# A change to a kernel

A Trainium2 kernel in Tile for eight cores. Each change is traced through the code before it is run; then its result is given, and at the end why.

## The inputs

From the reference program:

~~~python
kernel_name = 'mk_seq_postln_d1_jaxref_r4_b1a3d0'
~~~

The reference program's inputs, by name, type and shape, before any split over the cores:

~~~text
L0_attn_x: bfloat16 [4, 2048, 256]
L0_attn_norm_w: bfloat16 [256]
L0_attn_in_proj_w: bfloat16 [1024, 256]
L0_attn_out_proj_w: bfloat16 [256, 512]
L0_attn_conv_w_f: bfloat16 [512, 1, 4]
L0_attn_conv_b_f: bfloat16 [512]
L0_attn_xproj_w_f: bfloat16 [48, 512]
L0_attn_dtproj_w_f: bfloat16 [512, 16]
L0_attn_dtproj_b_f: bfloat16 [512]
L0_attn_A_log_f: bfloat16 [512, 16]
L0_attn_D_f: bfloat16 [512]
L0_attn_conv_w_b: bfloat16 [512, 1, 4]
L0_attn_conv_b_b: bfloat16 [512]
L0_attn_xproj_w_b: bfloat16 [48, 512]
L0_attn_dtproj_w_b: bfloat16 [512, 16]
L0_attn_dtproj_b_b: bfloat16 [512]
L0_attn_A_log_b: bfloat16 [512, 16]
L0_attn_D_b: bfloat16 [512]
L0_ffn_gate_w: bfloat16 [10, 256]
L0_ffn_gate_b: bfloat16 [10]
L0_ffn_expert_w: bfloat16 [8, 256, 256]
L0_ffn_expert_b: bfloat16 [8, 256]
~~~

## The kernel

This version passes the check below.

~~~python
import concourse.bass as bass
import concourse.tile as tile
from concourse import mybir
F32 = mybir.dt.float32
BF = mybir.dt.bfloat16
HF = mybir.dt.float16
FR = mybir.dt.float32r
ALU = mybir.AluOpType
ACT = mybir.ActivationFunctionType
PSUM = bass.MemoryType.PSUM
DRAM = bass.MemoryType.DRAM
CH = [4, 4, 4, 4]
NC = len(CH)
C0 = [sum(CH[:i]) for i in range(NC)]
TM = max(CH) * 128
KM = max(CH)
NB = 16
G = 4
N = 16
EPS = 1e-5
def input_shard_spec():
    return {"L0_attn_x": (("core_a", "core_b"), None, None)}
def kernel(tc, ins, outs):
    from contextlib import ExitStack
    with ExitStack() as es:
        es.enter_context(tc.manual_schedule())
        _body(tc, ins, outs, es)
def _body(tc, ins, outs, es):
    nc = tc.nc
    V, S, P_, T_, Y = nc.vector, nc.scalar, nc.gpsimd, nc.tensor, nc.sync
    i_ = {k[len("L0_"):]: v for k, v in ins.items()}
    x = i_["attn_x"]
    out = outs[0]
    def pool(name, bufs=1, space=None):
        kw = {} if space is None else {"space": space}
        return es.enter_context(tc.tile_pool(name=name, bufs=bufs, **kw))
    wp = pool("w")
    cp = pool("c")
    tp = pool("t", 2)
    pb = pool("pb", 2, PSUM)
    py = pool("py", 2, PSUM)
    pm = pool("pm", 2, PSUM)
    dr = pool("dr", 1, DRAM)
    pid = nc.partition_id()
    dirv = pid % 2
    xb = [wp.tile([128, 256], BF, name=f"xb{j}") for j in range(NB)]
    def load_x(j):
        off = dirv * (128 * (15 - 2 * j)) + 128 * j
        Y.dma_start(out=xb[j][:], in_=x[0, bass.ds(off, 128), :])
    KW = 16 + 4 + 4 + 64 + 4 + 64
    wfb = wp.tile([128, 2, KW], BF, name="wfb")
    inw = [tp.tile([128, 4, 256], BF, name=f"inw{q}", tag="a", bufs=5) for q in range(2)]
    def load_small(eng, s, f, names):
        o = 0
        for nm, w in (("conv_w_", 16), ("conv_b_", 4), ("dtproj_b_", 4), ("A_log_", 64), ("D_", 4), ("dtproj_w_", 64)):
            src = i_["attn_" + nm + f]
            if nm in names:
                nd = len(src.shape)
                if nd == 3:
                    src = src.rearrange("(p g) a k -> p (g a k)", g=4)
                elif nd == 2:
                    src = src.rearrange("(p g) k -> p (g k)", g=4)
                else:
                    src = src.rearrange("(p g) -> p g", g=4)
                eng.dma_start(out=wfb[:, s, o:o + w], in_=src)
            o += w
    xpw = tp.tile([48, 2, 512], BF, name="xpw", tag="a", bufs=5)
    nw = wp.tile([128, 2], BF, name="nw")
    for s, f in enumerate("fb"):
        load_small(Y, s, f, ("conv_w_",))
    Y.dma_start(out=inw[0][:], in_=i_["attn_in_proj_w"][0:512, :].rearrange("(p g) c -> p g c", g=4))
    Y.dma_start(out=nw[:], in_=i_["attn_norm_w"].rearrange("(h p) -> p h", h=2))
    for j in range(CH[0]):
        load_x(j)
    for s, f in enumerate("fb"):
        Y.dma_start(out=xpw[:, s, :], in_=i_["attn_xproj_w_" + f][:, :])
    Y.dma_start(out=inw[1][:], in_=i_["attn_in_proj_w"][512:1024, :].rearrange("(p g) c -> p g c", g=4))
    opw = tp.tile([128, 2, 512], BF, name="opw", tag="a", bufs=5)
    gw = wp.tile([10, 256], BF, name="gw")
    gb = wp.tile([1, 10], BF, name="gb")
    eb = wp.tile([8, 256], BF, name="eb")
    ew = wp.tile([128, 2, 8, 256], BF, name="ew")
    zt = wp.tile([128, 512], HF, name="zt")
    dbd = dr.tile([KM, 128, 16, 128], HF, name="dbd")
    def late_loads0():
        for q in range(4):
            Y.dma_start(out=dbd[:, :, q * 4:q * 4 + 4, :].rearrange("k p n t -> p k (n t)"), in_=zt[:].unsqueeze(1).to_broadcast([128, KM, 512]))
    def late_loads():
        Y.dma_start(out=opw[:], in_=i_["attn_out_proj_w"].rearrange("(h p) d -> p h d", h=2))
        for j in range(CH[0], NB):
            load_x(j)
        Y.dma_start(out=gw[:], in_=i_["ffn_gate_w"][:, :])
        Y.dma_start(out=gb[:], in_=i_["ffn_gate_b"].rearrange("(a n) -> a n", a=1))
        Y.dma_start(out=eb[:], in_=i_["ffn_expert_b"][:, :])
        for h in range(2):
            Y.dma_start(out=ew[:, h], in_=i_["ffn_expert_w"][:, h * 128:(h + 1) * 128, :].rearrange("e p h -> p e h"))
    S.preload_act_table_set("natural_log_exp_and_others")
    epsT = wp.tile([128, 1], F32, name="epsT")
    V.memset(epsT[:], EPS)
    V.memset(zt[:], 0.0)
    onesw = wp.tile([128, 128], BF, name="onesw")
    V.memset(onesw[:], 1.0)
    I = wp.tile([128, 128], BF, name="I")
    J = wp.tile([128, 128], BF, name="J")
    P_.affine_select(out=I[:], in_=onesw[:], pattern=[[-1, 128]], compare_op=ALU.is_equal, fill=0.0, base=0, channel_multiplier=1)
    P_.affine_select(out=J[:], in_=onesw[:], pattern=[[1, 128]], compare_op=ALU.is_equal, fill=0.0, base=-127, channel_multiplier=1)
    for s, f in enumerate("fb"):
        load_small(P_, s, f, ("conv_b_", "dtproj_b_"))
    for s, f in enumerate("fb"):
        load_small(P_, s, f, ("A_log_", "D_", "dtproj_w_"))
    for q in range(14):
        wm = pm.tile([128, 512], F32, name="m")
        T_.matmul(wm[:], lhsT=zt[:, 0:128], rhs=zt[:], start=True, stop=True)
    tab = wp.tile([128, 8], F32, name="tab")
    V.memset(tab[:], 0.0)
    V.memset(tab[:, 1::2], 1.0)
    dsel = wp.tile([128, 2], F32, name="dsel")
    V.tensor_copy(dsel[:, 1:2], tab[:, bass.ds(pid, 1)])
    V.tensor_scalar(out=dsel[:, 0:1], in0=dsel[:, 1:2], scalar1=-1.0, scalar2=1.0, op0=ALU.mult, op1=ALU.add)
    def select(dst, a, b, tmp):
        n = a.shape[0]
        V.tensor_scalar(out=tmp, in0=a, scalar1=dsel[:n, 0:1], scalar2=None, op0=ALU.mult)
        V.scalar_tensor_tensor(out=dst, in0=b, scalar=dsel[:n, 1:2], in1=tmp, op0=ALU.mult, op1=ALU.add)
    Pm = wp.tile([128, 128], BF, name="Pm")
    tmpP = wp.tile([128, 128], BF, name="tmpP")
    select(Pm[:], I[:], J[:], tmpP[:])
    ws = wp.tile([128, KW], F32, name="ws")
    tmpW = wp.tile([128, KW], F32, name="tmpW")
    select(ws[:, 0:16], wfb[:, 0, 0:16], wfb[:, 1, 0:16], tmpW[:, 0:16])
    cw = ws[:, 0:16]
    cb_ = ws[:, 16:20]
    db_ = ws[:, 20:24]
    Al = ws[:, 24:88]
    Dv = ws[:, 88:92]
    nwf = wp.tile([128, 2], F32, name="nwf")
    dcw = tp.tile([128, 4, 4, 128], BF, name="dcw", tag="h", bufs=3)
    for g in range(G):
        for k in range(4):
            if g == 3:
                S.activation(dcw[:, g, k, :], I[:], ACT.Copy, scale=cw[:, g * 4 + k:g * 4 + k + 1])
            else:
                V.tensor_scalar(out=dcw[:, g, k, :], in0=I[:], scalar1=cw[:, g * 4 + k:g * 4 + k + 1], scalar2=None, op0=ALU.mult)
    V.tensor_copy(nwf[:], nw[:])
    xps = wp.tile([48, 512], BF, name="xps")
    tmpX = wp.tile([48, 512], BF, name="tmpX")
    A = wp.tile([128, 64], F32, name="A")
    wsb = wp.tile([128, 64], BF, name="wsb")
    xpT = wp.tile([128, 4, 64], BF, name="xpT")
    dtT = wp.tile([16, 4, 128], BF, name="dtT")
    cwt = wp.tile([128, 2, 4, 4, 128], HF, name="cwt")
    IR = wp.tile([128, 128], FR, name="IR")
    JR = wp.tile([128, 128], FR, name="JR")
    P2 = wp.tile([128, 128], BF, name="P2")
    dD = wp.tile([128, 4, 128], BF, name="dD")
    zw = wp.tile([128, 2, 4, 128], HF, name="zw")
    opT = wp.tile([128, 4, 256], FR, name="opT")
    gT = wp.tile([128, 2, 10], BF, name="gT")
    def w_conv():
        for g in range(G):
            for h in range(2):
                ps = pm.tile([128, 4, 128], F32, name="m")
                T_.matmul(ps[:], lhsT=inw[0][:, g, h * 128:(h + 1) * 128], rhs=dcw[:, g], start=True, stop=True)
                if h:
                    S.activation(cwt[:, h, :, g, :], ps[:], ACT.Copy, scale=nwf[:, h:h + 1])
                else:
                    V.tensor_scalar(out=cwt[:, h, :, g, :], in0=ps[:], scalar1=nwf[:, h:h + 1], scalar2=None, op0=ALU.mult)
    def w_x():
        select(xps[:], xpw[:, 0, :], xpw[:, 1, :], tmpX[:])
        select(ws[:, 24:KW], wfb[:, 0, 24:KW], wfb[:, 1, 24:KW], tmpW[:, 24:KW])
        V.tensor_copy(wsb[:], ws[:, 92:156])
        V.memset(xpT[:], 0.0)
        psx = pm.tile([128, 4, 64], F32, name="m")
        xv = xps[:].rearrange("e (p g) -> e g p", g=4)
        for g in range(G):
            T_.matmul(psx[:, g, 0:48], lhsT=xv[:, g, :], rhs=I[0:48, 0:48], start=True, stop=True)
        V.tensor_copy(xpT[:, :, 0:16], psx[:, :, 0:16])
        V.tensor_copy(xpT[:, :, 32:64], psx[:, :, 16:48])
        psd = pm.tile([16, 4, 128], F32, name="m")
        for g in range(G):
            T_.matmul(psd[:, g, :], lhsT=wsb[:, g * 16:(g + 1) * 16], rhs=I[:], start=True, stop=True)
        V.tensor_copy(dtT[:], psd[:])
        S.activation(A[:], Al, ACT.Exp)
        V.tensor_scalar(out=A[:], in0=A[:], scalar1=-1.0, scalar2=-1e-24, op0=ALU.mult, op1=ALU.min)
        for g in range(G):
            V.tensor_scalar(out=dD[:, g, :], in0=I[:], scalar1=Dv[:, g:g + 1], scalar2=None, op0=ALU.mult)
        V.tensor_copy(IR[:], I[:])
    def late_weights():
        for h in range(2):
            ps = pm.tile([128, 4, 128], F32, name="m")
            for g in range(G):
                T_.matmul(ps[:, g, :], lhsT=inw[1][:, g, h * 128:(h + 1) * 128], rhs=I[:], start=True, stop=True)
            S.activation(zw[:, h], ps[:], ACT.Copy, scale=nwf[:, h:h + 1])
            yield 0.5
    def late_weights2():
        ov = opw[:].rearrange("p h (q g) -> p h g q", g=4)
        for gg in range(2):
            ps = pm.tile([128, 2, 256], F32, name="m")
            for k in range(2):
                for h in range(2):
                    T_.matmul(ps[:, k, h * 128:(h + 1) * 128], lhsT=ov[:, h, gg * 2 + k, :], rhs=I[:], start=True, stop=True)
            S.activation(opT[:, gg * 2:gg * 2 + 2, :], ps[:], ACT.Copy, scale=0.5)
            yield 0.5
        ps = pm.tile([128, 2, 10], F32, name="m")
        for h in range(2):
            T_.matmul(ps[:, h, :], lhsT=gw[:, h * 128:(h + 1) * 128], rhs=I[0:10, 0:10], start=True, stop=True)
        S.activation(gT[:], ps[:], ACT.Copy)
        S.activation(P2[:], Pm[:], ACT.Copy, scale=2.0)
        S.activation(JR[:], J[:], ACT.Copy)
        yield 0.5
    st = [dict() for _ in range(NC)]
    state = wp.tile([128, G, N], F32, name="state")
    dec2 = [wp.tile([128, G, N], F32, name=f"dec{q}") for q in range(2)]
    ent = wp.tile([128, G, N], FR, name="ent")
    xtail = wp.tile([128, 2, 3], HF, name="xtail")
    V.memset(xtail[:], 0.0)
    def lnexp():
        S.preload_act_table_set("natural_log_exp_and_others")
    def rstd(dst, var, scale, tmp):
        S.activation(tmp, var, ACT.Ln, bias=epsT[:], scale=scale)
        S.activation(dst, tmp, ACT.Exp, scale=-0.5)
    def rms(c):
        nb = CH[c]
        T = nb * 128
        d = st[c]
        ss = tp.tile([128, 8], F32, name="ss")
        sq = tp.tile([128, 256], BF, name="sq", bufs=1)
        for k in range(nb):
            S.activation(sq[:], xb[C0[c] + k][:], ACT.Square, accum_out=ss[:, k:k + 1])
            if k % 2:
                yield 0.3
        rs = tp.tile([128, 8], F32, name="rs")
        rstd(rs[:, :nb], ss[:, :nb], 1.0 / 256, tp.tile([128, 8], F32, name="rt")[:, :nb])
        xss = []
        for k in range(nb):
            xs = tp.tile([128, 256], HF, name="xs", bufs=4)
            xss.append(xs)
            if c == 0:
                V.tensor_scalar(out=xs[:], in0=xb[C0[c] + k][:], scalar1=rs[:, k:k + 1], scalar2=None, op0=ALU.mult)
            else:
                S.activation(xs[:], xb[C0[c] + k][:], ACT.Copy, scale=rs[:, k:k + 1])
        yield 1.2
        xn = d["xn"] = tp.tile([128, 2, 3 + TM], HF, name="xn", bufs=1)
        S.activation(xn[:, :, 0:3], xtail[:], ACT.Copy)
        pss = []
        for k0 in range(0, nb, 2):
            ps = pm.tile([128, 2, 2, 128], F32, name="m")
            pss.append(ps)
            for k in range(2):
                for h in range(2):
                    T_.matmul(ps[:, h, k, :], lhsT=xss[k0 + k][:, h * 128:(h + 1) * 128], rhs=Pm[:], start=True, stop=True)
            yield 0.3
        yield 0.7
        for k0 in range(0, nb, 2):
            S.activation(xn[:, :, 3 + k0 * 128:3 + (k0 + 2) * 128].rearrange("p h (k t) -> p h k t", k=2), pss[k0 // 2][:], ACT.Copy)
        if c + 1 < NC:
            S.activation(xtail[:], xn[:, :, T:T + 3], ACT.Copy)
        yield 1.0
    def conv_mm(c, g):
        T = CH[c] * 128
        xn = st[c]["xn"]
        ps = pm.tile([128, 512], F32, name="m")
        q = 0
        for k in range(4):
            for h in range(2):
                T_.matmul(ps[:, :T], lhsT=cwt[:, h, k, g, :], rhs=xn[:, h, k:k + T], start=(q == 0), stop=(q == 7))
                q += 1
                if q == 4:
                    yield 0.55
        return ps
    def conv0():
        for g in range(G):
            m = conv_mm(0, g)
            ps = None
            while ps is None:
                try:
                    next(m)
                except StopIteration as e:
                    ps = e.value
            xc = tp.tile([128, TM], HF, name="xc", bufs=8)
            st[0].setdefault("xc", []).append(xc)
            S.activation(xc[:], ps[:], ACT.Silu, bias=cb_[:, g:g + 1])
    def z_mm(c, g):
        T = CH[c] * 128
        xn = st[c]["xn"]
        ps = pm.tile([128, 512], F32, name="m")
        for h in range(2):
            T_.matmul(ps[:, :T], lhsT=zw[:, h, g, :], rhs=xn[:, h, 3:3 + T], start=(h == 0), stop=(h == 1))
        sz = tp.tile([128, TM], HF, name="sz", bufs=8)
        st[c].setdefault("sz", []).append(sz)
        return sz, ps
    def conv_z(c):
        xcs = []
        if c:
            prev = None
            for g in range(G):
                ps = yield from conv_mm(c, g)
                if prev is not None:
                    S.activation(prev[0][:], prev[1][:], ACT.Copy)
                xc = tp.tile([128, TM], HF, name="xc", bufs=8)
                xcs.append(xc)
                prev = (xc, ps)
                yield 0.55
            S.activation(prev[0][:], prev[1][:], ACT.Copy)
        zs = []
        for g in range(G):
            sz, ps = z_mm(c, g)
            yield 0.45
            if g < 2:
                S.activation(sz[:], ps[:], ACT.Copy)
                ps = sz
            zs.append((sz, ps))
        yield 0.4
        for sz, ps in zs[2:]:
            S.activation(sz[:], ps[:], ACT.Silu)
        for g, xc in enumerate(xcs):
            S.activation(xc[:], xc[:], ACT.Silu, bias=cb_[:, g:g + 1])
        for sz, ps in zs[:2]:
            S.activation(sz[:], ps[:], ACT.Silu)
        if c:
            st[c]["xc"] = xcs
        lnexp()
        yield (3.2 if c < 2 or C0[c - 2] >= 8 else 1.0)
    def xproj(c):
        nb = CH[c]
        T = nb * 128
        d = st[c]
        xd = d["xd"] = tp.tile([64, TM], HF, name="xd")
        ps = pm.tile([64, 512], F32, name="m")
        for g in range(G):
            T_.matmul(ps[:, :T], lhsT=xpT[:, g, :], rhs=d["xc"][g][:, :T], start=(g == 0), stop=(g == G - 1))
        yield 0.8
        S.activation(xd[:, :T], ps[:, :T], ACT.Copy)
        yield 0.8
        cd = dr.tile([16, TM], HF, name=f"cd{c}")
        Y.dma_start(out=cd[:, :T], in_=xd[48:64, :T])
        d["cd"] = cd
        d["cbp"] = []
        d["db"] = []
        if c == 0:
            for n in range(0, N, 2):
                load_c(c, n)
            d["db"] = [cp.tile([128, KM, 4, 128], HF, name=f"db{q}") for q in range(2)]
            bt = d["bt"] = tp.tile([128, 8, 16], F32, name="bt", bufs=1)
            ps = pm.tile([128, 8, 64], F32, name="m")
            for k in range(nb):
                T_.matmul(ps[:, k, :], lhsT=xd[:, k * 128:(k + 1) * 128], rhs=I[0:64, 0:64], start=True, stop=True)
            V.tensor_copy(bt[:, :nb, :], ps[:, :nb, 32:48])
        if True:
            base = dbd[:]
            for k in range(nb):
                dst = bass.AP(tensor=base.tensor, offset=base.offset + k * 128 * 2048, ap=[[128, 16], [2049, 128]])
                Y.dma_start(out=dst, in_=xd[32:48, k * 128:(k + 1) * 128])
        if c == 0:
            for q in range(2, 4):
                load_b(c, q)
        yield 0.2
    def load_c(c, n):
        T = CH[c] * 128
        d = st[c]
        cbt = cp.tile([128, 2, TM], HF, name=f"cb{n}")
        Y.dma_start(out=cbt[:, :, :T], in_=d["cd"][n:n + 2, :T].partition_broadcast(128))
        d["cbp"].append(cbt)
    def load_b(c, q):
        nb = CH[c]
        t = cp.tile([128, KM, 4, 128], HF, name=f"db{q}")
        Y.dma_start(out=t[:, :nb], in_=dbd[:nb, :, q * 4:q * 4 + 4, :].rearrange("k p n t -> p k n t"))
        st[c]["db"].append(t)
    def bdiag0(c, n):
        d = st[c]
        bt = d["bt"]
        t = d["db"][n // 4]
        nb = CH[c]
        if n >= 8:
            return
        if n % 4 != 3:
            for k in range(nb):
                V.tensor_scalar(out=t[:, k, n % 4, :], in0=I[:], scalar1=bt[:, k, n:n + 1], scalar2=None, op0=ALU.mult)
        else:
            P_.affine_select(out=t[:, :nb, n % 4, :], in_=bt[:, :nb, n:n + 1].to_broadcast([128, nb, 128]),
                             pattern=[[0, nb], [-1, 128]], compare_op=ALU.is_equal, fill=0.0, base=0, channel_multiplier=1)
    def a0(c):
        if c:
            for g in range(G):
                S.activation(dec2[c % 2][:, g, :], A[:, g * 16:(g + 1) * 16], ACT.Exp, scale=st[c]["dl"][g][:, 0:1])
    def dt_mm(c, g):
        dl = tp.tile([128, TM], F32, name="dl", bufs=8)
        st[c].setdefault("dl", []).append(dl)
        ps = pm.tile([128, 512], F32, name="m")
        T_.matmul(ps[:], lhsT=dtT[:, g, :], rhs=st[c]["xd"][0:16, :], start=True, stop=True)
        return ps
    def ut(c, g):
        nb = CH[c]
        T = nb * 128
        d = st[c]
        u = tp.tile([128, TM], BF, name="u")
        eng = V if c == 0 or g == 1 else P_
        eng.tensor_tensor(u[:, :T], d["dl"][g][:, :T], d["xc"][g][:, :T], ALU.mult)
        (V if c == 0 else P_).memset(d["dl"][g][:, 0:1], 1e28)
        yield 0.5
        ps = pm.tile([128, 8, 128], BF, name="m")
        for k in range(nb):
            T_.transpose(ps[:, k, :], u[:, k * 128:(k + 1) * 128], I[:])
        yield 0.5
        t = tp.tile([128, KM, 128], BF, name="ut", bufs=8)
        d.setdefault("ut", []).append(t)
        S.activation(t[:, :nb, :], ps[:, :nb, :], ACT.Copy)
        yield 0.5
    def prologue(c):
        yield from rms(c)
        yield from conv_z(c)
        if c >= 2 and C0[c - 2] < 8:
            yield from outproj(c - 2)
        yield from xproj(c)
        ps = []
        for g in range(G):
            p = dt_mm(c, g)
            yield 0.35
            if g < 2:
                S.activation(st[c]["dl"][g][:], p[:], ACT.Copy)
                p = st[c]["dl"][g]
            ps.append(p)
        yield 0.3
        for g in (2, 3, 0, 1):
            S.activation(st[c]["dl"][g][:], ps[g][:], ACT.Softplus, bias=db_[:, g:g + 1])
        lnexp()
        a0(c)
        yield 2.3
        yield from uts(c, [0, 1])
    def uts(c, gs):
        gens = [ut(c, g) for g in gs]
        for _ in range(3):
            for q in gens:
                next(q, None)
                yield 0.3
            yield 0.5
    groups = [list(range(8))]
    part = [None] * NB
    def gather(src, nblk, name, dt_):
        ev = dr.tile([8, 128, nblk, 256], dt_, name=name)
        with tc.collective(replica_groups=groups, shared_outs=[ev[:]], sems=1) as cc:
            (recv,) = cc.sems
            inc = cc.remote_dma_broadcast_einops(ev[:], src, remote_sem=recv, repeat="R p k f -> S R p k f")
            cc.wait_inc(recv, inc, acquire=[ev[:]])
        return ev
    def outproj(c):
        d = st[c]
        d["ev"] = []
        for k0 in range(0, CH[c], 2):
            pss = []
            for k in (k0, k0 + 1):
                ps = pm.tile([128, 256], F32, name="m")
                pss.append(ps)
                for g in range(G):
                    T_.matmul(ps[:], lhsT=d["yg"][g][:, k * 128:(k + 1) * 128], rhs=opT[:, g, :], start=(g == 0), stop=(g == G - 1))
                yield 0.5
            if k0 == 0:
                yield 1.2
            for ps in pss:
                snd = tp.tile([128, 1, 256], FR, name="snd", bufs=3)
                S.activation(snd[:, 0, :], ps[:], ACT.Copy)
                d["ev"].append(gather(snd[:].bitcast(F32), 1, f"ex{c}_{len(d['ev'])}", F32))
                yield 0.4
    def receive(c):
        sp = (pid + 1 - 2 * dirv).with_bounds(min_val=0, max_val=7, guaranteed_mod_val=0, out_of_modulus=1)
        for k in range(CH[c]):
            pt = wp.tile([128, 1, 256], FR, name=f"part{c}_{k}")
            Y.dma_start(out=pt[:].bitcast(F32), in_=st[c]["ev"][k][bass.ds(sp, 1)].rearrange("a p k f -> (a p) k f"))
            part[15 - (C0[c] + k)] = pt[:, 0, :]
        yield 0.2
    ob = {c: wp.tile([128, CH[c], 256], BF, name=f"ob{c}") for c in range(NC) if C0[c] >= 8}
    def op_mm(c, ps, k, gs, first, last, pre=False):
        d = st[c]
        j = C0[c] + k
        q = 0
        if first:
            T_.matmul(ps, lhsT=P2[:], rhs=xb[j][:], start=not pre, stop=False, skip_group_check=True)
            T_.matmul(ps, lhsT=JR[:], rhs=part[j], start=False, stop=False, skip_group_check=True)
        for g in gs:
            T_.matmul(ps, lhsT=d["yg"][g][:, k * 128:(k + 1) * 128], rhs=opT[:, g, :], start=False, stop=(last and g == gs[-1]), skip_group_check=True)
    def ln_apply(src, ps, ks, outs_, nm, tail):
        m = len(ps)
        s6 = tp.tile([128, 4, 6], F32, name="s6")
        mv = tp.tile([128, 4, 2], F32, name="mv")
        yield 0.8
        for q in range(m):
            V.bn_stats(s6[:, q, :], ps[q])
            V.bn_aggr(mv[:, q, :], s6[:, q, :])
        yield 0.8
        rs = tp.tile([128, 4], F32, name="rs4")
        rt = tp.tile([128, 4], F32, name="rt4")
        rstd(rs[:, :m], mv[:, :m, 1], 1.0, rt[:, :m])
        yield 0.8
        nm_ = tp.tile([128, 4], F32, name="nm4")
        V.scalar_tensor_tensor(out=nm_[:, :m], in0=mv[:, :m, 0], scalar=-1.0, in1=rs[:, :m], op0=ALU.mult, op1=ALU.mult)
        yield 0.8
        for q in range(m):
            if tail and q % 2:
                V.tensor_scalar(out=outs_[q], in0=ps[q], scalar1=rs[:, q:q + 1], scalar2=nm_[:, q:q + 1], op0=ALU.mult, op1=ALU.add)
            else:
                S.activation(outs_[q], ps[q], ACT.Identity, scale=rs[:, q:q + 1], bias=nm_[:, q:q + 1])
    def post(c, tail):
        d = st[c]
        nb = CH[c]
        x1 = tp.tile([128, KM, 256], HF, name="x1", bufs=1)
        xT = tp.tile([128, KM, 2, 128], HF, name="xT", bufs=1)
        pss = list(d.get("pss", []))
        for k0 in range(0, nb, 2):
            if tail:
                for k in range(2):
                    op_mm(c, pss[k0 // 2][:, k, :], k0 + k, [3], False, True)
            else:
                ps = pm.tile([128, 2, 256], F32, name="m")
                pss.append(ps)
                for k in range(2):
                    op_mm(c, ps[:, k, :], k0 + k, [0, 1, 2, 3], True, True)
            yield 0.7
        yield 0.7
        yield from ln_apply(None, [pss[k // 2][:, k % 2, :] for k in range(nb)], None, [x1[:, k, :] for k in range(nb)], "l1", tail)
        yield 0.7
        for k0 in range(0, nb, 2):
            pt = pm.tile([128, 2, 2, 128], F32, name="m")
            for k in range(2):
                for h in range(2):
                    T_.matmul(pt[:, k, h, :], lhsT=x1[:, k0 + k, h * 128:(h + 1) * 128], rhs=Pm[:], start=True, stop=True)
            yield 0.7
            if tail and k0:
                V.tensor_copy(xT[:, k0:k0 + 2], pt[:])
            else:
                S.activation(xT[:, k0:k0 + 2], pt[:], ACT.Copy)
        yield 0.7
        pl = pm.tile([128, KM, 16], F32, name="m")
        for k in range(nb):
            for h in range(2):
                T_.matmul(pl[:, k, 0:10], lhsT=xT[:, k, h, :], rhs=gT[:, h, :], start=(h == 0), stop=False)
            T_.matmul(pl[:, k, 0:10], lhsT=onesw[0:1, :], rhs=gb[:], start=False, stop=True)
        yield 0.7
        lg = tp.tile([128, KM, 10], F32, name="lg", bufs=1)
        S.activation(lg[:, :nb], pl[:, :nb, 0:10], ACT.Copy)
        yield 0.7
        yield 0.7
        m8 = tp.tile([128, KM, 8], F32, name="m8", bufs=1)
        for k in range(nb):
            V.max(m8[:, k, :], lg[:, k, :])
        ex = tp.tile([128, KM, 8], F32, name="ex", bufs=1)
        V.tensor_tensor(ex[:, :nb], lg[:, :nb, 0:8], m8[:, :nb, 0:1].to_broadcast([128, nb, 8]), ALU.subtract)
        w = tp.tile([128, KM, 8], F32, name="wr", bufs=1)
        V.tensor_tensor(w[:, :nb], lg[:, :nb, 0:8], m8[:, :nb, 1:2].to_broadcast([128, nb, 8]), ALU.is_ge)
        yield 0.7
        S.activation(ex[:, :nb], ex[:, :nb], ACT.Exp)
        yield 0.7
        yield 0.7
        V.tensor_tensor(w[:, :nb], w[:, :nb], ex[:, :nb], ALU.mult)
        den = tp.tile([128, KM, 1], F32, name="den", bufs=1)
        V.reduce_sum(den[:, :nb], w[:, :nb], axis=mybir.AxisListType.X)
        V.tensor_scalar(out=den[:, :nb], in0=den[:, :nb], scalar1=1e-37, scalar2=None, op0=ALU.max)
        V.reciprocal(den[:, :nb], den[:, :nb])
        V.tensor_tensor(w[:, :nb], w[:, :nb], den[:, :nb].to_broadcast([128, nb, 8]), ALU.mult)
        wb = tp.tile([128, KM, 8], BF, name="wb", bufs=1)
        V.tensor_copy(wb[:, :nb], w[:, :nb])
        yield 0.7
        pw = pm.tile([8, KM, 128], F32, name="m")
        for k in range(nb):
            T_.matmul(pw[:, k, :], lhsT=wb[:, k, :], rhs=I[:], start=True, stop=True)
        yield 0.7
        wT = tp.tile([8, KM, 128], BF, name="wT", bufs=1)
        S.activation(wT[:, :nb], pw[:, :nb], ACT.Copy)
        def accum(po, k, ts):
            T_.matmul(po, lhsT=wT[:, k, :], rhs=eb[:], start=True, stop=False, skip_group_check=True)
            for h in range(2):
                T_.matmul(po[:, h * 128:(h + 1) * 128], lhsT=xT[:, k, h, :], rhs=I[:], start=False, stop=False, skip_group_check=True)
            for e in range(8):
                T_.matmul(po, lhsT=I[:], rhs=ts[e][:], start=False, stop=(e == 7), skip_group_check=True)
        prev = None
        for k0 in range(0, nb, 2):
            m = min(2, nb - k0)
            tss = []
            for k in range(k0, k0 + m):
                ts = []
                for q in range(0, 4, 2 if tail else 1):
                    w2 = 2 if tail else 1
                    pe = (pb if tail else pm).tile([128, 2 * w2, 256], F32, name="b" if tail else "m")
                    for q2 in range(w2):
                        for h in range(2):
                            T_.matmul(pe[:, 2 * q2:2 * q2 + 2, :], lhsT=xT[:, k, h, :], rhs=ew[:, h, 2 * (q + q2):2 * (q + q2) + 2, :], start=(h == 0), stop=(h == 1))
                    for r_ in range(2 * w2):
                        t = tp.tile([128, 256], BF, name="ft", bufs=16)
                        ts.append(t)
                        e = 2 * q + r_
                        if tail and r_ % 2:
                            V.tensor_scalar(out=t[:], in0=pe[:, r_, :], scalar1=w[:, k, e:e + 1], scalar2=None, op0=ALU.mult)
                        else:
                            S.activation(t[:], pe[:, r_, :], ACT.Copy, scale=w[:, k, e:e + 1])
                    yield 0.55
                tss.append(ts)
            po = pm.tile([128, 2, 256], F32, name="m")
            for k in range(m):
                accum(po[:, k, :], k0 + k, tss[k])
            yield 0.7
            yield 0.7
            yield from ln_apply(None, [po[:, k, :] for k in range(m)], None, [ob[c][:, k0 + k, :] for k in range(m)], "l2", tail)
            yield 0.7
            if tail:
                yield from store(c, k0, m)
    def store(c, k0, nblk):
        b0 = C0[c] + k0
        ev = gather(ob[c][:, k0:k0 + nblk, :], nblk, f"og{c}_{k0}", BF)
        yield 5
        ev_ = ev[:]
        oa = out[:, :, :]
        L = 2048 * 256
        BK = 128 * 256
        for r in range(8):
            b = r // 2
            if r % 2 == 0:
                o0 = b * L + BK * b0
                src = ev[r]
            else:
                o0 = b * L + BK * (15 - b0 - nblk + 1)
                src = bass.AP(tensor=ev_.tensor, offset=ev_.offset + r * BK * nblk + 256 * (nblk - 1), ap=[[256 * nblk, 128], [-256, nblk], [1, 256]])
            r0 = (o0 - b * L) // 256
            Y.dma_start(out=out[b, r0:r0 + 128 * nblk, :].rearrange("(k p) f -> p k f", k=nblk), in_=src)
        yield 0.5
    def background(c):
        if c == 0:
            yield from uts(0, [1])
        yield from uts(c, [2, 3])
        if c == 0:
            yield from late_weights()
            yield from conv_z(0)
        own = c > 0 and C0[c - 1] >= 8
        if c + 1 < NC:
            yield from prologue(c + 1)
        if c == 0:
            yield from late_weights2()
        elif not own:
            yield from receive(c - 1)
        if own:
            while len(st[c - 1]["yg"]) < G:
                yield 0.5
            yield from post(c - 1, False)
            yield from store(c - 1, 0, CH[c - 1])
        if c == NC - 1:
            d = st[c]
            d["pss"] = []
            yield 0.5
            while len(d.get("yg", [])) < 3:
                yield 0.5
            for k0 in range(0, CH[c], 2):
                ps = pm.tile([128, 2, 256], F32, name="m")
                d["pss"].append(ps)
                T_.matmul(ps[:], lhsT=zt[:, 0:128], rhs=zt[:], start=True, stop=False, skip_group_check=True)
                for k in range(min(2, CH[c] - k0)):
                    op_mm(c, ps[:, k, :], k0 + k, [0, 1, 2], True, False, True)
                    yield 0.5
    items = [(c, g, n) for c in range(NC) for g in range(G) for n in range(0, N, 2)]
    LA = 4
    YD = 3
    at, bt_, yt_ = {}, {}, {}
    due = [0]
    bgs = [None] * NC
    def drain(c):
        if c >= 0 and bgs[c] is not None:
            for _ in bgs[c]:
                pass
    loads = []
    def emit_a(i):
        c, g, n = items[i]
        if g == 0 and n == 0 and c > 0:
            print("left a", c - 1, sum(1 for _ in bgs[c - 1]))
            for f, q in loads:
                f(c, q)
            loads.clear()
        a = tp.tile([128, 2, TM], F32, name="a", bufs=5)
        at[i] = a
        for j in range(2):
            S.activation(a[:, j, :], st[c]["dl"][g][:], ACT.Exp, scale=A[:, g * 16 + n + j:g * 16 + n + j + 1])
    def emit_b(i):
        c, g, n = items[i]
        d = st[c]
        if c == 0 and g == 0:
            bdiag0(c, n)
            bdiag0(c, n + 1)
        b = pb.tile([128, 2, 512], F32, name="b")
        bt_[i] = b
        for j in range(2):
            m = n + j
            for k in range(CH[c]):
                T_.matmul(b[:, j, k * 128:(k + 1) * 128], lhsT=d["ut"][g][:, k, :], rhs=d["db"][m // 4][:, k, m % 4, :], start=True, stop=(c == 0 or k > 0), skip_group_check=True)
                if c and k == 0:
                    T_.matmul(b[:, j, 0:1], lhsT=IR[:], rhs=ent[:, g, m:m + 1], start=False, stop=True, skip_group_check=True)
    def emit_acc(i, hc):
        c, g, n = items[i]
        d = st[c]
        if n == 0:
            yt_[c, g] = py.tile([128, 512], F32, name="y")
            T_.matmul(yt_[c, g][:], lhsT=dD[:, g, :], rhs=d["xc"][g][:], start=True, stop=False, skip_group_check=True)
        for j in range(2):
            T_.matmul(yt_[c, g][:], lhsT=IR[:], rhs=hc[:, j, :], start=False, stop=(n + j == N - 1), skip_group_check=True)
            if j == 0:
                T_.matmul(yt_[c, g][:], lhsT=zt[:, 0:128], rhs=zt[:], start=False, stop=False, skip_group_check=True)
    def emit_yg(i):
        c, g, n = items[i]
        d = st[c]
        yg = tp.tile([128, TM], FR, name="yg", bufs=5)
        d.setdefault("yg", []).append(yg)
        V.tensor_tensor(yg[:], yt_[c, g][:], d["sz"][g][:], ALU.mult)
    def run():
        ia = ib = 0
        pend, ypend = [], []
        for i, (c, g, n) in enumerate(items):
            if g == 0 and n == 0:
                if c:
                    print("left", c - 1, sum(1 for _ in bgs[c - 1]))
                drain(c - 1)
                bgs[c] = background(c)
                due[0] = i
            while ia < len(items) and ia <= i + LA:
                emit_a(ia)
                ia += 1
            while ib < len(items) and ib <= i + 1:
                emit_b(ib)
                ib += 1
            if c and n == 12 and g < G - 1:
                P_.tensor_tensor(ent[:, g + 1, :], dec2[c % 2][:, g + 1, :], state[:, g + 1, :], ALU.mult)
            if c + 1 < NC and g == G - 1 and n == 10:
                drain(c)
                P_.tensor_tensor(ent[:, 0, :], dec2[(c + 1) % 2][:, 0, :], state[:, 0, :], ALU.mult)
            while due[0] <= i:
                v = next(bgs[c], None)
                if v is None:
                    break
                due[0] = max(due[0], i - 1) + v
            h = tp.tile([128, 2, TM], F32, name="h", bufs=3)
            V.tensor_tensor_scan(h[:].rearrange("p j t -> p (j t)"), at.pop(i)[:].rearrange("p j t -> p (j t)"), bt_.pop(i)[:].rearrange("p j t -> p (j t)"), 0.0, ALU.mult, ALU.add)
            hc = tp.tile([128, 2, TM], FR, name="hc", bufs=3)
            P_.tensor_tensor(hc[:], h[:], st[c]["cbp"][n // 2][:], ALU.mult)
            if c + 1 < NC:
                Y.dma_start(out=state[:, g, n:n + 2], in_=h[:, :, TM - 1])
                if g == G - 1:
                    loads.append((load_c, n))
                    if n % 4 == 2:
                        loads.append((load_b, n // 4))
                    while loads and "cd" in st[c + 1]:
                        f, q = loads.pop(0)
                        f(c + 1, q)
            pend.append((i, hc))
            if len(pend) > 2:
                q, hq = pend.pop(0)
                emit_acc(q, hq)
                if items[q][2] == N - 2:
                    ypend.append((i + YD, q))
            if ypend and ypend[0][0] <= i:
                emit_yg(ypend.pop(0)[1])
        while pend:
            q, hq = pend.pop(0)
            emit_acc(q, hq)
            if items[q][2] == N - 2:
                emit_yg(q)
        print("left", NC - 1, sum(1 for _ in bgs[NC - 1]))
    late_loads()
    late_loads0()
    for _ in rms(0):
        pass
    w_conv()
    select(ws[:, 16:24], wfb[:, 0, 16:24], wfb[:, 1, 16:24], tmpW[:, 16:24])
    w_x()
    conv0()
    for _ in xproj(0):
        pass
    for g in range(G):
        p = dt_mm(0, g)
        S.activation(st[0]["dl"][g][:], p[:], ACT.Softplus, bias=db_[:, g:g + 1])
    lnexp()
    for _ in ut(0, 0):
        pass
    run()
    c = NC - 1
    for _ in post(c, True):
        pass
~~~

## The check

Each version is built for the chip and then run in the instruction-level simulator with its race detector on. The run must end, and the outputs must be finite and agree with the reference within bounds. A version can fail by a data race, a semaphore race, a deadlock, NaN or inf, wrong values, a read of memory that it has not written, or a refusal by the build. The simulator fills memory that was never written with NaN and refuses most reads of bytes that still belong to an earlier tile. Tile gives a tile its slot at its first write; tiles of one tag take their slots in the order in which the code first writes them, while other ready work may be reordered; a deadlock over slots is found when the kernel is built. The race detector takes semaphore waits and drains, with what follows from them, as order. Queue order serves between TensorE's matmuls and transposes, except in the row-tile case below; on another engine it does not order a compute instruction's write after an earlier compute instruction's read, whatever the distance. It also counts as data races, when nothing orders them, two engines on one PSUM bank and 32-partition quadrant, reads included; two matmuls from different row tiles of one tiling mode into one bank and quadrant; and two Pool instructions in which different Q7 cores both read or both write the same 16 partitions, the cores being counted from each operand's start partition. A wait on an engine's compute instruction covers its earlier compute instructions. Most reads of SBUF or PSUM bytes last written under another tensor's name are refused, padding included.

## Change 1, to the kernel above

~~~diff
--- before.py
+++ after.py
@@ -208,6 +208,23 @@
         S.activation(JR[:], J[:], ACT.Copy)
         yield 0.5
     st = [dict() for _ in range(NC)]
+    def par(*gens):
+        live = [[0.0, q, g_] for q, g_ in enumerate(gens)]
+        now = 0.0
+        while live:
+            live.sort(key=lambda e: (e[0], e[1]))
+            e = live[0]
+            if e[0] > now:
+                yield e[0] - now
+                now = e[0]
+            v = next(e[2], None)
+            if v is None:
+                live.remove(e)
+            else:
+                e[0] += v
+    def seq(*gens):
+        for g_ in gens:
+            yield from g_
     state = wp.tile([128, G, N], F32, name="state")
     dec2 = [wp.tile([128, G, N], F32, name=f"dec{q}") for q in range(2)]
     ent = wp.tile([128, G, N], FR, name="ent")
@@ -265,7 +282,7 @@
                 T_.matmul(ps[:, :T], lhsT=cwt[:, h, k, g, :], rhs=xn[:, h, k:k + T], start=(q == 0), stop=(q == 7))
                 q += 1
                 if q == 4:
-                    yield 0.55
+                    yield 0.85
         return ps
     def conv0():
         for g in range(G):
@@ -299,7 +316,7 @@
                 xc = tp.tile([128, TM], HF, name="xc", bufs=8)
                 xcs.append(xc)
                 prev = (xc, ps)
-                yield 0.55
+                yield 0.85
             S.activation(prev[0][:], prev[1][:], ACT.Copy)
         zs = []
         for g in range(G):
@@ -319,7 +336,7 @@
         if c:
             st[c]["xc"] = xcs
         lnexp()
-        yield (3.2 if c < 2 or C0[c - 2] >= 8 else 1.0)
+        yield (0.3 if c == 0 else 3.2 if c < 2 or C0[c - 2] >= 8 else 1.0)
     def xproj(c):
         nb = CH[c]
         T = nb * 128
@@ -406,7 +423,6 @@
         S.activation(t[:, :nb, :], ps[:, :nb, :], ACT.Copy)
         yield 0.5
     def prologue(c):
-        yield from rms(c)
         yield from conv_z(c)
         if c >= 2 and C0[c - 2] < 8:
             yield from outproj(c - 2)
@@ -425,7 +441,8 @@
         lnexp()
         a0(c)
         yield 2.3
-        yield from uts(c, [0, 1])
+        yield from uts(c, [0])
+        st[c]["ready"] = True
     def uts(c, gs):
         gens = [ut(c, g) for g in gs]
         for _ in range(3):
@@ -481,11 +498,11 @@
         m = len(ps)
         s6 = tp.tile([128, 4, 6], F32, name="s6")
         mv = tp.tile([128, 4, 2], F32, name="mv")
-        yield 0.8
+        yield 0.6
         for q in range(m):
             V.bn_stats(s6[:, q, :], ps[q])
             V.bn_aggr(mv[:, q, :], s6[:, q, :])
-        yield 0.8
+        yield 0.7
         rs = tp.tile([128, 4], F32, name="rs4")
         rt = tp.tile([128, 4], F32, name="rt4")
         rstd(rs[:, :m], mv[:, :m, 1], 1.0, rt[:, :m])
@@ -570,14 +587,12 @@
                 T_.matmul(po[:, h * 128:(h + 1) * 128], lhsT=xT[:, k, h, :], rhs=I[:], start=False, stop=False, skip_group_check=True)
             for e in range(8):
                 T_.matmul(po, lhsT=I[:], rhs=ts[e][:], start=False, stop=(e == 7), skip_group_check=True)
-        prev = None
-        for k0 in range(0, nb, 2):
-            m = min(2, nb - k0)
-            tss = []
-            for k in range(k0, k0 + m):
+        def experts(k0, tss):
+            for k in (k0, k0 + 1):
                 ts = []
-                for q in range(0, 4, 2 if tail else 1):
-                    w2 = 2 if tail else 1
+                tss.append(ts)
+                w2 = 2 if tail else 1
+                for q in range(0, 4, w2):
                     pe = (pb if tail else pm).tile([128, 2 * w2, 256], F32, name="b" if tail else "m")
                     for q2 in range(w2):
                         for h in range(2):
@@ -590,17 +605,24 @@
                             V.tensor_scalar(out=t[:], in0=pe[:, r_, :], scalar1=w[:, k, e:e + 1], scalar2=None, op0=ALU.mult)
                         else:
                             S.activation(t[:], pe[:, r_, :], ACT.Copy, scale=w[:, k, e:e + 1])
-                    yield 0.55
-                tss.append(ts)
+                    yield 0.6
+        def finish(k0, tss):
             po = pm.tile([128, 2, 256], F32, name="m")
-            for k in range(m):
+            for k in range(2):
                 accum(po[:, k, :], k0 + k, tss[k])
-            yield 0.7
-            yield 0.7
-            yield from ln_apply(None, [po[:, k, :] for k in range(m)], None, [ob[c][:, k0 + k, :] for k in range(m)], "l2", tail)
-            yield 0.7
+            yield 1.0
+            yield from ln_apply(None, [po[:, k, :] for k in range(2)], None, [ob[c][:, k0 + k, :] for k in range(2)], "l2", tail)
+            yield 0.5
             if tail:
-                yield from store(c, k0, m)
+                yield from store(c, k0, 2)
+        t0, t1 = [], []
+        yield from experts(0, t0)
+        if tail:
+            yield from finish(0, t0)
+            yield from experts(2, t1)
+        else:
+            yield from par(finish(0, t0), experts(2, t1))
+        yield from finish(2, t1)
     def store(c, k0, nblk):
         b0 = C0[c] + k0
         ev = gather(ob[c][:, k0:k0 + nblk, :], nblk, f"og{c}_{k0}", BF)
@@ -621,13 +643,13 @@
             Y.dma_start(out=out[b, r0:r0 + 128 * nblk, :].rearrange("(k p) f -> p k f", k=nblk), in_=src)
         yield 0.5
     def background(c):
+        own = c > 0 and C0[c - 1] >= 8
         if c == 0:
-            yield from uts(0, [1])
-        yield from uts(c, [2, 3])
-        if c == 0:
-            yield from late_weights()
-            yield from conv_z(0)
-        own = c > 0 and C0[c - 1] >= 8
+            yield from par(uts(c, [1, 2, 3]), seq(late_weights(), conv_z(0), rms(1)))
+        elif c + 1 < NC:
+            yield from par(uts(c, [1, 2, 3]), rms(c + 1))
+        else:
+            yield from uts(c, [1, 2, 3])
         if c + 1 < NC:
             yield from prologue(c + 1)
         if c == 0:
@@ -638,38 +660,34 @@
             while len(st[c - 1]["yg"]) < G:
                 yield 0.5
             yield from post(c - 1, False)
-            yield from store(c - 1, 0, CH[c - 1])
         if c == NC - 1:
-            d = st[c]
-            d["pss"] = []
+            yield from par(store(c - 1, 0, CH[c - 1]), preacc(c))
+    def preacc(c):
+        d = st[c]
+        d["pss"] = []
+        yield 0.5
+        while len(d.get("yg", [])) < 3:
             yield 0.5
-            while len(d.get("yg", [])) < 3:
+        for k0 in range(0, CH[c], 2):
+            ps = pm.tile([128, 2, 256], F32, name="m")
+            d["pss"].append(ps)
+            T_.matmul(ps[:], lhsT=zt[:, 0:128], rhs=zt[:], start=True, stop=False, skip_group_check=True)
+            for k in range(min(2, CH[c] - k0)):
+                op_mm(c, ps[:, k, :], k0 + k, [0, 1, 2], True, False, True)
                 yield 0.5
-            for k0 in range(0, CH[c], 2):
-                ps = pm.tile([128, 2, 256], F32, name="m")
-                d["pss"].append(ps)
-                T_.matmul(ps[:], lhsT=zt[:, 0:128], rhs=zt[:], start=True, stop=False, skip_group_check=True)
-                for k in range(min(2, CH[c] - k0)):
-                    op_mm(c, ps[:, k, :], k0 + k, [0, 1, 2], True, False, True)
-                    yield 0.5
     items = [(c, g, n) for c in range(NC) for g in range(G) for n in range(0, N, 2)]
     LA = 4
     YD = 3
     at, bt_, yt_ = {}, {}, {}
     due = [0]
     bgs = [None] * NC
-    def drain(c):
-        if c >= 0 and bgs[c] is not None:
-            for _ in bgs[c]:
-                pass
     loads = []
+    def until_ready(c):
+        while c > 0 and "ready" not in st[c]:
+            next(bgs[c - 1])
     def emit_a(i):
         c, g, n = items[i]
-        if g == 0 and n == 0 and c > 0:
-            print("left a", c - 1, sum(1 for _ in bgs[c - 1]))
-            for f, q in loads:
-                f(c, q)
-            loads.clear()
+        until_ready(c)
         a = tp.tile([128, 2, TM], F32, name="a", bufs=5)
         at[i] = a
         for j in range(2):
@@ -697,7 +715,7 @@
         for j in range(2):
             T_.matmul(yt_[c, g][:], lhsT=IR[:], rhs=hc[:, j, :], start=False, stop=(n + j == N - 1), skip_group_check=True)
             if j == 0:
-                T_.matmul(yt_[c, g][:], lhsT=zt[:, 0:128], rhs=zt[:], start=False, stop=False, skip_group_check=True)
+                T_.matmul(yt_[c, g][:, 0:256], lhsT=zt[:, 0:128], rhs=zt[:, 0:256], start=False, stop=False, skip_group_check=True)
     def emit_yg(i):
         c, g, n = items[i]
         d = st[c]
@@ -711,10 +729,9 @@
             if g == 0 and n == 0:
                 if c:
                     print("left", c - 1, sum(1 for _ in bgs[c - 1]))
-                drain(c - 1)
                 bgs[c] = background(c)
                 due[0] = i
-            while ia < len(items) and ia <= i + LA:
+            while ia < len(items) and ia <= i + LA and (ia <= i + 1 or items[ia][0] == 0 or "ready" in st[items[ia][0]]):
                 emit_a(ia)
                 ia += 1
             while ib < len(items) and ib <= i + 1:
@@ -722,8 +739,8 @@
                 ib += 1
             if c and n == 12 and g < G - 1:
                 P_.tensor_tensor(ent[:, g + 1, :], dec2[c % 2][:, g + 1, :], state[:, g + 1, :], ALU.mult)
-            if c + 1 < NC and g == G - 1 and n == 10:
-                drain(c)
+            if c + 1 < NC and g == G - 1 and n == 14:
+                until_ready(c + 1)
                 P_.tensor_tensor(ent[:, 0, :], dec2[(c + 1) % 2][:, 0, :], state[:, 0, :], ALU.mult)
             while due[0] <= i:
                 v = next(bgs[c], None)
@@ -737,12 +754,12 @@
             if c + 1 < NC:
                 Y.dma_start(out=state[:, g, n:n + 2], in_=h[:, :, TM - 1])
                 if g == G - 1:
-                    loads.append((load_c, n))
+                    loads.append((i + 2, load_c, c + 1, n))
                     if n % 4 == 2:
-                        loads.append((load_b, n // 4))
-                    while loads and "cd" in st[c + 1]:
-                        f, q = loads.pop(0)
-                        f(c + 1, q)
+                        loads.append((i + 2, load_b, c + 1, n // 4))
+            while loads and loads[0][0] <= i and "cd" in st[loads[0][2]]:
+                _, f, cc_, q = loads.pop(0)
+                f(cc_, q)
             pend.append((i, hc))
             if len(pend) > 2:
                 q, hq = pend.pop(0)
~~~

### Trace

1. The diff, in order.
- `par` and `seq` are new Python generators: `par` interleaves emission by time, `seq` runs its generators one after another.
- The yields in `conv_mm`, `conv_z` and `ln_apply` change, which moves emission only.
- `prologue` loses `rms(c)`, ends on `uts(c, [0])` and sets `st[c]["ready"]`.
- `post` splits into `experts` and `finish`, run under `par` when not tail (tags "m", "ft", "s6", "mv").
- `background` runs `uts(c, [1, 2, 3])` beside `late_weights`, `conv_z(0)` and `rms` (tags "u" and "m", two slots each).
- `preacc` is split out and runs beside `store`.
- `drain` becomes `until_ready`; the flush of `loads` in `emit_a` becomes a due time of i + 2.
- The dummy matmul in `emit_acc` shrinks to 256 columns.
- `emit_a` lookahead is gated on "ready".
- The `ent[:, 0, :]` product moves from `n == 10` to `n == 14`.

2. Does removing `drain` leave background work unfinished? `print("left", c - 1, sum(1 for _ in bgs[c - 1]))` still exhausts the generator at each chunk start, and the last print exhausts chunk 3. `preacc` loops until three yg exist, and all four have been emitted by the end of the `while pend` loop, before that print. No Python loop runs for ever.

3. Is chunk 1 ready in time? For c = 0 the sequence costs 1.0 (late_weights) + 2.5 (conv_z) + 4.1 (rms) = 7.6. `conv_z(1)` costs 4 × 1.7 + 1.8 + 0.4 + 3.2 = 12.2, and "cd" appears after 1.6 more, at 21.4. "ready" comes at 21.4 + 0.2 + 1.4 + 0.3 + 2.3 + 2.4 = 28.0. For c = 1: 4.2 + 10.0 + 4.8 (outproj) + 1.6 = 20.6, ready near 27.2. A chunk has 32 items, so both are in time.

4. Do the loads arrive before their use? `load_b` q = 0 is queued at item 26 (g = 3, n = 2 is item 25, due 27) and so is emitted at iteration 27. Correcting that sentence: it is queued at 25 and emitted at 27. `emit_b` of (1,0,0) is at iteration 31. `load_b` q = 3 is queued at 31, due 33, which is item (1,0,2); `emit_b` of (1,0,12) comes at iteration (1,0,10). `load_c` n = 14 is due at (1,0,2) and read at (1,0,14). The lists fill in order, so the indices are right.

5. Are dl resets before the reads? `memset(d["dl"][g][:, 0:1], 1e28)` for g = 1, 2, 3 is emitted by time 0.6; `emit_a` of item 8 (g = 1) is at iteration 4. `a0(c)` reads column 0 in `prologue`, before `uts(c, [0])`. `ut[1]` is appended at 2.8, while `emit_b` of item 8 is at iteration 7. Those hold.

6. Slots of "u" under three generators: `tp` has 2 buffers. Round one writes u1, u2, u3 before any of their transposes. In iteration 1 VectorE gets u3 (needing u1's slot) and then scan(1). In iteration 2 TensorE gets b(3), which needs b(1)'s slot and so scan(1), ahead of the transposes of u1. With strict code order per engine that is a cycle: u3 → transpose u1 → b(3) → scan(1) → u3. If ready work may pass blocked work, scan(1) goes ahead of u3 and the cycle opens. The effect of `tc.manual_schedule()` on this is not printed, so this stays a possible deadlock.

7. Slots of "m" in the same window: first writes run z0, ps1, z1, ps2, z2, ps3, z3 in two slots. Taking whichever slot frees, z2 follows the ScalarE copy of ps1, ps3 the copy of ps2, z3 the Silu of z2; the ScalarE order is t1, t2, Silu z2, Silu z3, t3. No cycle arises between these two engines by themselves.

8. `par(finish(0, t0), experts(2, t1))`: po holds one "m" slot while pe tiles pass through the other; each pe is read within its own step. The 16 "ft" tiles: `accum` for t0 is emitted first, so its slots release to t1. This closes given free-slot choice.

9. The dummy matmul `yt_[c, g][:, 0:256]` adds zero with `start=False` inside one bank, after the dD matmul with `start=True` set the columns. Harmless.

10. The moved `ent` write. In `run`, each iteration does in order: the `emit_a` loop, `while ib < len(items) and ib <= i + 1: emit_b(ib)`, the `n == 12` product, then `if c + 1 < NC and g == G - 1 and n == 14`. Take i = 31, item (0,3,14). `ib` stands at 32 on entry, since iteration 30 emitted through 31. So `emit_b(32)`, item (1,0,0), is emitted first. There c = 1, and at k == 0 it issues `rhs=ent[:, g, m:m + 1]` for g = 0, m = 0 and 1.

11. Who has written `ent[:, 0, 0:2]` by then? The `n == 12` product is under `if c and`, so it writes nothing in chunk 0, and it only reaches g + 1. The `n == 14` product of chunk 0 follows `emit_b(32)` in the same iteration. `ent = wp.tile([128, G, N], FR, name="ent")` has no memset. At `n == 10` the write stood two iterations earlier. Dependencies follow code order, so the matmul has no producer, and the later Pool write can only be ordered after it.

12. Could the read see harmless bytes? The matmul multiplies IR by the column and adds it into `b[:, j, 0:1]`; unwritten memory holds NaN, so it is a read of never-written bytes. Chunks 2 and 3 would instead read stale values for m = 0 and 1. The other groups are right: `n == 12` precedes the `emit_b` at n = 14.

13. Weighing. The read of `ent[:, 0, 0:2]` before any write holds on every schedule, because emission order fixes it. The "u" slot cycle would be met earlier, at the build, but only if engines may not pass blocked work. The forecast is a failure by a read of unwritten memory, with a build-time deadlock as the second possibility.

Verdict before the run: it reads memory that it has not written, or goes out of bounds (chance of passing: 3 in 100).

### Result

The version deadlocked.

~~~text
concourse.bass_interp.DeadlockException: Deadlock detected!
Tile u_574 (needed by I-575, InstTensorTensor from kernel.py::414) is waiting for a slot of tag 'u' (without tag= or offset=, a tile's tag is its name) of pool 't' (bufs=2); all of that tag's slots are held by u_531, u_565.
Tile a_545 (needed by I-546, InstActivation from kernel.py::694) is waiting for a slot of tag 'a' (without tag= or offset=, a tile's tag is its name) of pool 't' (bufs=5); all of that tag's slots are held by a_488, a_491, a_494, a_497, opw_155.
If the tiles on a line above must be live at the same time, raise bufs= for their tag or give some of them another tag.
Core 0, ins I-547, InstActivation from kernel.py::694 deadlocked waiting for instruction I-546, InstActivation from kernel.py::694 to start in instruction I-547
Core 0, ins I-573, InstActivation from kernel.py::192 deadlocked waiting for instruction I-547, InstActivation from kernel.py::694 to start in instruction I-573
Core 0, ins I-576, InstMemset from kernel.py::415 deadlocked waiting for instruction I-575, InstTensorTensor from kernel.py::414 to complete in instruction I-576
Core 0, ins I-579, InstMatmult from kernel.py::304 deadlocked waiting for instruction I-573, InstActivation from kernel.py::192 to complete in instruction I-579
Core 0, ins I-582, InstTensorScalarPtr from kernel.py::751 deadlocked waiting for instruction I-576, InstMemset from kernel.py::415 to start in instruction I-582
Core 0, ins I-584, InstTensorTensor from kernel.py::753 deadlocked waiting for instruction I-582, InstTensorScalarPtr from kernel.py::751 to complete in instruction I-584
Core 0, ins I-585, InstDMACopy from kernel.py::755 deadlocked waiting for instruction I-582, InstTensorScalarPtr from kernel.py::751 to complete in instruction I-585
Core 0, ins I-587, InstActivation from kernel.py::694 deadlocked waiting for instruction I-546, InstActivation from kernel.py::694 to start in instruction I-587
[cut]
~~~

## Trying a fix

Step 6: u_574 is u3, behind u_531 (u1) and u_565 (u2); scan I-582 queues behind it. The blocking TensorE entry is I-579, reached through a_545 and I-573, ahead of u1's transposes. Pairwise staging also bounds "m". Steps 10 to 12's unwritten ent needs n == 12.

~~~diff
--- before.py
+++ after.py
@@ -645,10 +645,11 @@
     def background(c):
         own = c > 0 and C0[c - 1] >= 8
+        us = seq(uts(c, [1]), uts(c, [2, 3]))
         if c == 0:
-            yield from par(uts(c, [1, 2, 3]), seq(late_weights(), conv_z(0), rms(1)))
+            yield from par(us, seq(late_weights(), conv_z(0), rms(1)))
         elif c + 1 < NC:
-            yield from par(uts(c, [1, 2, 3]), rms(c + 1))
+            yield from par(us, rms(c + 1))
         else:
-            yield from uts(c, [1, 2, 3])
+            yield from us
         if c + 1 < NC:
             yield from prologue(c + 1)
@@ -740,5 +741,5 @@
             if c and n == 12 and g < G - 1:
                 P_.tensor_tensor(ent[:, g + 1, :], dec2[c % 2][:, g + 1, :], state[:, g + 1, :], ALU.mult)
-            if c + 1 < NC and g == G - 1 and n == 14:
+            if c + 1 < NC and g == G - 1 and n == 12:
                 until_ready(c + 1)
                 P_.tensor_tensor(ent[:, 0, :], dec2[(c + 1) % 2][:, 0, :], state[:, 0, :], ALU.mult)
~~~

u3 now follows u1's transposes. By the yields, at most two "m" tiles are live: in chunk 0, u1's spans 0.8 to 1.6, the other two 3.5 to 4.9, between z's release at 3.2 and rms at 5.3. Chunks 1 and 2 slip 1.5: outproj's last read falls near 19.2, before the sixth yg at 20. The ent write precedes emit_b(32). No space is added. Remaining risks are that narrow yg margin and races hidden by the deadlock. Chance of passing: 74 in 100.

The patched version was refused by the build.

~~~text
(Matmult: I-1413)Source Kernel "test_kernel:timed_kernel"File "kernel.py",line 709 [INTERNAL_ERROR] [NCC_IXCG864] ISA check failed - Please open a support ticket at https:/issues/new. You may also be able to obtain more information using the 'XLA_IR_DEBUG' and 'XLA_HLO_DEBUG' environment variables.
~~~

### A second try, on top of the first

The deadlock over u_574 is gone; the first patch got past the slots, and the build now refuses another instruction. The first edit adds one line, so 709 is the carry matmul in emit_b: IR times ent[:, g, m:m + 1] into b[:, j, 0:1], a float32r matmul of one column. The message does not name the broken rule, and the unchanged kernel passes with the same form. Likely the one-column float32r form, together with what surrounds it after the ent product moved, fails the ISA test. A repair must keep the value and order of the carry without that form. IR and ent hold 4-byte words, so both can be read as float32 with bitcast(F32), as the snd tiles are. The ent product returns to n == 10, its place in the passing kernel, two iterations before emit_b(32).

~~~diff
--- before.py
+++ after.py
@@ -707,5 +707,5 @@
                 T_.matmul(b[:, j, k * 128:(k + 1) * 128], lhsT=d["ut"][g][:, k, :], rhs=d["db"][m // 4][:, k, m % 4, :], start=True, stop=(c == 0 or k > 0), skip_group_check=True)
                 if c and k == 0:
-                    T_.matmul(b[:, j, 0:1], lhsT=IR[:], rhs=ent[:, g, m:m + 1], start=False, stop=True, skip_group_check=True)
+                    T_.matmul(b[:, j, 0:1], lhsT=IR[:].bitcast(F32), rhs=ent[:, g, m:m + 1].bitcast(F32), start=False, stop=True, skip_group_check=True)
     def emit_acc(i, hc):
         c, g, n = items[i]
@@ -741,5 +741,5 @@
             if c and n == 12 and g < G - 1:
                 P_.tensor_tensor(ent[:, g + 1, :], dec2[c % 2][:, g + 1, :], state[:, g + 1, :], ALU.mult)
-            if c + 1 < NC and g == G - 1 and n == 12:
+            if c + 1 < NC and g == G - 1 and n == 10:
                 until_ready(c + 1)
                 P_.tensor_tensor(ent[:, 0, :], dec2[(c + 1) % 2][:, 0, :], state[:, 0, :], ALU.mult)
~~~

The carry is the same identity product over the same bytes, read as float32, so the refused float32r form is gone and values hold. At n == 10, iteration 29, ready stands near 28.0 or 28.7, so until_ready forces little emission. No tile or byte is added. The rule behind NCC_IXCG864 is only inferred: another instruction may fail it, or the cause may lie in the waits. Chance of passing: 57 in 100.

The patched version passed the check.

The second patched version, not run on a chip, confirms the `uts` and `ent` repairs together; neither was tested alone. "needs n == 12" is too strong: `n == 10` passed. What NCC_IXCG864 objected to stays unknown, since `bitcast(F32)` and `n == 10` went in together, and blaming the float32r form was a guess. The patch cures the slot fault. It gives up staging three `u` at once and the move to `n == 14`.

## Why change 1 failed

The check's rule decides the case: slots go in code order at first write, and the message shows VectorE and ScalarE keeping code order. That TensorE holds the transposes of `u1` behind I-579 follows from the yields (1.0 against 1.4), not from a printed line. A tile's first write must therefore not wait for a reader that is queued behind work needing that write. Before the change, `uts(0, [1])` ran to its end before `uts(c, [2, 3])`, so at most two `u` tiles stood ahead of their transposes.

The build's refusal of the `emit_b` carry matmul is a separate fault, and its message names no rule. The runs show only that one of the two last edits, or both, removed it.

On a chip. The build stops while the instructions are being ordered, so no program exists and nothing reaches a chip.

The trace in hindsight. Step 6 found a whole cycle over "u", "u3 → transpose u1 → b(3) → scan(1) → u3", then left it open because the effect of `tc.manual_schedule()` "is not printed". The message has the scan waiting for the memset before it to start, so VectorE kept code order. The hand-timed yields, which interleave emission, already pointed that way.

Step 7, "No cycle arises between these two engines by themselves", is not refuted as worded, since the reported cycle also runs through VectorE, but it left out the `emit_a` activations that share ScalarE, and `opw` holding one of five "a" slots until `late_weights2`. Step 13 then ranked a simulator fault above one met at the build.

Steps 10 to 12 hold by emission order, but no run reached that read. The patched version emits the `ent[:, 0, :]` product at `n == 10`, ahead of `emit_b(32)`. Neither the trace nor the first try's forecast foresaw the build's refusal of the carry matmul.

To carry over. When generators are interleaved under a manual schedule, count the tiles of each tag first written before the oldest one's last reader is emitted. If that exceeds `bufs`, follow each engine's queue, in code order, from the blocked write to that reader, including slots of other tags that long-lived tiles hold.
